# A change to a kernel

A Trainium2 kernel in raw Bass. Each change is traced through the code before it is run; then its result is given, and at the end why.

## The inputs

From the reference program:

~~~python
kernel_name = 'mk_decoder_postln_d2_seqx_r8_5637a0'
~~~

The reference program's inputs, by name, type and shape:

~~~text
x: float32 [32, 64, 128]
ctx_1024: float32 [32, 64, 128]
mask_BxS2_bf1: bool [32, 64]
L0_attn_Wq: float32 [128, 128]
L0_attn_bq: float32 [128]
L0_attn_Wk: float32 [128, 128]
L0_attn_bk: float32 [128]
L0_attn_Wv: float32 [128, 128]
L0_attn_bv: float32 [128]
L0_xattn_Wq: float32 [128, 128]
L0_xattn_bq: float32 [128]
L0_xattn_Wk: float32 [128, 128]
L0_xattn_bk: float32 [128]
L0_xattn_Wv: float32 [128, 128]
L0_xattn_bv: float32 [128]
L0_xattn_Wo: float32 [128, 128]
L0_xattn_bo: float32 [128]
L0_ffn_Wq: float32 [128, 128]
L0_ffn_bq: float32 [128]
L0_ffn_Wk: float32 [128, 128]
L0_ffn_bk: float32 [128]
L0_ffn_Wv: float32 [128, 128]
L0_ffn_bv: float32 [128]
L0_ffn_Wo: float32 [128, 128]
L0_ffn_bo: float32 [128]
L0_ffn_Wg: float32 [128, 8]
L0_ffn_bg: float32 [8]
L0_ffn_W1: float32 [8, 128, 512]
L0_ffn_b1: float32 [8, 512]
L0_ffn_W2: float32 [8, 512, 128]
L0_ffn_b2: float32 [8, 128]
L1_attn_w_qkv: float32 [128, 384]
L1_attn_b_qkv: float32 [384]
L1_attn_w_out: float32 [128, 128]
L1_attn_b_out: float32 [128]
L1_xattn_Wq: float32 [128, 128]
L1_xattn_bq: float32 [128]
L1_xattn_Wk: float32 [128, 128]
L1_xattn_bk: float32 [128]
L1_xattn_Wv: float32 [128, 128]
L1_xattn_bv: float32 [128]
L1_xattn_Wo: float32 [128, 128]
L1_xattn_bo: float32 [128]
L1_xattn_g0: float32 [128]
L1_xattn_b0: float32 [128]
L1_xattn_g1: float32 [128]
L1_xattn_b1: float32 [128]
L1_ffn_router_w: float32 [8, 128]
L1_ffn_w_gate: float32 [8, 256, 128]
L1_ffn_w_up: float32 [8, 256, 128]
L1_ffn_w_down: float32 [8, 128, 256]
~~~

## The kernel

This version passes the check below. Parts that the changes do not touch are left out, as marked.

~~~python
from contextlib import ExitStack
import concourse.bass as bass
from concourse import mybir
F32 = mybir.dt.float32
F16 = mybir.dt.float16
BF16 = mybir.dt.bfloat16
U8 = mybir.dt.uint8
ALU = mybir.AluOpType
ACT = mybir.ActivationFunctionType
AX = mybir.AxisListType.X
P = 128
D = 128
SEQ = 64
BATCH = 32
TOKENS = BATCH * SEQ
CHUNK = 512
TILES = CHUNK // P
SEQS = CHUNK // SEQ
SLOTS = 2
# ... lines 20 to 23 left out
GROUPS = 4
# ... lines 25 to 39 left out
W_MHA = {(m, w): 7 + 4 * m + n for m in range(3) for n, w in enumerate("qkvo")}
# ... lines 41 to 55 left out
C_MHA = {(m, w): 4 + 2 * m + n for m in range(3) for n, w in enumerate("qk")}
C_B1 = 10
C_PART = C_B1 + E * D0
NC = C_PART + 2
# ... lines 60 to 69 left out
def schedule():
# ... lines 71 to 74 left out
    def single(a):
# ... lines 76 to 83 left out
        for s in range(SLOTS):
            yield ("split", ("p", a, s))
            yield ("bank", ("pt", a, s))
        for s in range(SLOTS):
            yield ("bank", ("o", a, s))
            if a:
                yield ("split", ("o", a, s))
# ... lines 91 to 100 stand in the diff
        for i in range(VRING):
            yield ("bank", ("mv", m, i))
        for i in range(n + 3):
            if i < n:
                yield ("bank", ("n", m, i, 0))
                yield ("bank", ("n", m, i, 1))
# ... lines 107 to 127 left out
    def ffn(f):
# ... lines 129 to 136 left out
        for i in range(n + FLAG):
            if i < n:
                yield ("bank", ("up", f, i))
                if f == 1:
                    yield ("bank", ("ga", f, i))
                yield ("ring", ("h", f, i))
# ... lines 143 to 148 stand in the diff
    yield from mha(0)
    yield from tr("x2")
    yield from single(1)
    yield from tr("x3")
    yield from ffn(0)
    yield from tr("x4")
# ... lines 155 to 160 left out
class Signal:
    def __init__(self, sem, steps, inc=1, base=0):
        self.sem, self.steps, self.inc, self.base = sem, list(steps), inc, base
        self.at = {x: n for n, x in enumerate(self.steps)}
    def after(self, it, step):
        return it * (len(self.steps) * self.inc) + (self.base + (self.at[step] + 1) * self.inc)
    def before(self, it, step):
        return it * (len(self.steps) * self.inc) + (self.base + self.at[step] * self.inc)
def build(nc, t):
# ... lines 170 to 180 left out
    ctx = ExitStack()
    with ctx:
        def sb(name, shape, dt):
            return ctx.enter_context(nc.sbuf_tensor(name, shape, dt))
        def sem(name):
            return ctx.enter_context(nc.semaphore(name))
# ... lines 187 to 189 left out
        cb = sb("cb", [P, NC], F32)
# ... lines 191 to 199 left out
        xs = sb("xs", [P, SLOTS, TILES, D], F32)
        ys = sb("ys", [P, SLOTS, TILES, D], F32)
        os_ = ys[:].rearrange("p s t d -> p s (t d)")
        zs = sb("zs", [P, SLOTS, TILES, D], F32)
        qs = zs[:].rearrange("p s t d -> p s (t d)")
        xt = sb("xt", [P, SLOTS, 2, CHUNK], F16)
        ct = sb("ct", [P, SLOTS, 2, CHUNK], F16)
        qh = sb("qh", [P, SLOTS, 2, CHUNK], F16)
# ... lines 208 to 214 stand in the diff
        rden = sb("rden", [P, 2, 256], F32)
        mx = sb("mx", [P, SLOTS, TILES, HEADS], F32)
        mhl = sb("mhl", [P, 2, P], BF16)
        mt = sb("mt", [P, 2, P], BF16)
        amask = sb("amask", [P, SLOTS, CHUNK], BF16)
        kmask8 = sb("kmask8", [P, SLOTS, CHUNK], U8)
# ... lines 221 to 223 left out
        rstd = sb("rstd", [P, SLOTS, TILES], F32)
        sm = sb("sm", [P, SLOTS, 4, TILES], F32)
        gates = sb("gates", [P, SLOTS, TILES, E], F32)
        gw = sb("gw", [P, SLOTS, 12, TILES, E], F32)
        gm = sb("gm", [P, SLOTS, 8, TILES], F32)
        gstack = qstack[:, :, 0].rearrange("p s (t c) -> p s t c", t=TILES)
# ... lines 230 to 238 stand in the diff
        stage_in = [sem(f"stage_in{i}") for i in range(2)]
        rot_done, w_hi, w_lo = sem("rot_done"), sem("w_hi"), sem("w_lo")
        small_prep, pool_prep = sem("small_prep"), sem("pool_prep")
        dve_link = sem("dve_link")
        pool_cleared = sem("pool_cleared")
# ... lines 244 to 250 stand in the diff
        acc_full = [Signal(sem(f"acc_full{b}"), accs[b::2]) for b in range(2)]
        acc_read = [Signal(sem(f"acc_read{b}"), accs[b::2], base=1) for b in range(2)]
        hi = Signal(sem("split_hi"), splits)
        from_sbuf = [x for x in splits if x[0] in ("p", "mo") or x[:2] in (("q", 0), ("k", 0), ("mk", 0))]
        lo = Signal(sem("split_lo"), from_sbuf)
        hidden = [r for r in rings if r[0] == "h"]
        r_hi = Signal(sem("ring_hi"), hidden)
        r_lo = Signal(sem("ring_lo"), rings)
# ... lines 259 to 270 stand in the diff
        v_hi = Signal(sem("v_hi"), [(m, i) for m in range(3) for i in range(n_tiles)])
        den_ln = Signal(sem("den_ln"), halves3)
        den_done = Signal(sem("den_reciprocal"), halves3)
        variance = Signal(sem("variance"), pairs(lns))
        rstd_done = Signal(sem("rstd"), pairs(lns))
        normed = Signal(sem("normalised"), pairs(lns[:2] + ["x1"] + lns[2:]))
        masks_ready = Signal(sem("masks_ready"), range(SLOTS))
        gate_in = Signal(sem("gate_shifted"), pairs(range(2)))
        gate_exp = Signal(sem("gate_exp"), pairs(range(2)))
        gate_stack = Signal(sem("gate_stack"), range(SLOTS))
# ... lines 281 to 285 left out
        def full_sem(name):
            return full_of(name).sem
        def full_value(it, name):
            return full_of(name).after(it, name)
        def read_sem(name):
            return read_of(name).sem
        def read_value(it, name):
            return read_of(name).after(it, name)
# ... lines 294 to 297 left out
        def split_sem(name):
            return lo.sem if name in lo.at else read_sem(name)
        def split_value(it, name):
            return lo.after(it, name) if name in lo.at else read_value(it, name)
        def used_sem(ri):
            r = rings[ri]
            return full_sem(ends[r]) if r in ends else r_used.sem
# ... lines 305 to 310 left out
        def bank_of(name):
            return bank[bank_at[name] % BANKS] if name in bank_at else acc[acc_at[name] % 2]
# ... lines 313 to 327 left out
        def _(sp):
            zf = zs[:].rearrange("p s t d -> p (s t d)")
            yf = ys[:].rearrange("p s t d -> p (s t d)")
            sp.dma_start(kc[:], t["consts"]).then_inc(consts_in, 16)
            sp.dma_start(cb[:], t["col_bias"]).then_inc(consts_in, 16)
            sp.dma_start(r32[:].rearrange("p r c -> p (r c)")[:, 0:NS], t["consts16"]).then_inc(consts_in, 16)
            sp.dma_start(yf[:, 0:1024], t["row_bias"][:, 0:1024]).then_inc(consts_in, 16)
            sp.dma_start(zf[:, 0:NR - 1024], t["row_bias"][:, 1024:NR]).then_inc(consts_in, 16)
            for n, (o, c) in enumerate(pieces):
# ... lines 337 to 369 stand in the diff
            mm = nc.tensor.matmul
            def prod3(out, left, right, first=True, last=True, check=False):
                mm(out, left(0), right(0), start=first, stop=False, skip_group_check=check)
                mm(out, left(0), right(1), start=False, stop=False, skip_group_check=check)
                return mm(out, left(1), right(0), start=False, stop=last, skip_group_check=check)
# ... lines 375 to 378 left out
            def transposed(it, name, src, eye=K_ID):
                pe.wait_ge(free_sem(name), free_value(it, name))
                o = bank_of(name)
                for i in range(TILES):
                    last = nc.tensor.transpose(o[:, i * P:(i + 1) * P], src[:, i, :], kc[:, eye:eye + P])
                last.then_inc(full_sem(name), 1)
            def token_major(it, name, src, s, col, bias, n=D):
# ... lines 386 to 392 left out
                last.then_inc(full_sem(name), 1)
            def feature_major(it, name, col, src, s):
                pe.wait_ge(free_sem(name), free_value(it, name))
                prod3(bank_of(name)[:], weight(col), lambda k: src[:, s, k]).then_inc(full_sem(name), 1)
            def single(it, a, tname):
                for s in range(SLOTS):
                    pe.wait_ge(split_sem(("T", tname, s)), split_value(it, ("T", tname, s)))
# ... lines 400 to 402 left out
                for s in range(SLOTS):
                    pe.wait_ge(split_sem(("k", a, s)), split_value(it, ("k", a, s)))
# ... lines 405 to 408 left out
                    last.then_inc(full_sem(("s", a, s)), 1)
                for s in range(SLOTS):
                    pe.wait_ge(split_sem(("p", a, s)), split_value(it, ("p", a, s)))
# ... lines 412 to 417 left out
                    last.then_inc(full_sem(("pt", a, s)), 1)
                for s in range(SLOTS):
                    pe.wait_ge(read_sem(("pt", a, s)), read_value(it, ("pt", a, s)))
# ... lines 421 to 425 left out
                    last.then_inc(full_sem(("o", a, s)), 1)
                if a:
                    for s in range(SLOTS):
                        pe.wait_ge(split_sem(("o", a, s)), split_value(it, ("o", a, s)))
                        token_major(it, ("wo", a, s), oh, s, W_ONE[a, "o"] * D, R_ONE[a, "o"] * D)
            def mha(it, m, tname):
# ... lines 432 to 444 stand in the diff
                        a0 = (i % TILES) * P + b * SEQ
                        for p in range(2):
                            out = o[64 * p:64 * p + 64, b * 64:(b + 1) * 64]
                            prod3(out, cols(src, s, a0, SEQ), weight(W_MHA[m, "v"] * D + 64 * p, 64), last=False)
                            c = R_MHA[m, "v"] * D + 64 * p
                            last = mm(out, ones_rows[:, 0:SEQ], rb[:, c:c + 64], start=False, stop=True)
                    last.then_inc(full_sem(("mv", m, i)), 1)
                def scores(i):
                    s = i // TILES
                    if i % TILES == 0:
                        pe.wait_ge(k_in[s].sem, k_in[s].after(it, m))
                        pe.wait_ge(q_in[s].sem, q_in[s].after(it, m))
                        if m == 0:
                            pe.wait_ge(masks_ready.sem, masks_ready.after(it, s))
                    for hb in range(2):
                        pe.wait_ge(free_sem(("n", m, i, hb)), free_value(it, ("n", m, i, hb)))
                        o = bank_of(("n", m, i, hb))
                        for gi in range(2):
# ... lines 463 to 469 stand in the diff
                                    last = mm(out, ones_rows[:, 0:SEQ], repeat(amask[:, s, c0:c0 + SEQ], 4), start=False, stop=True)
                        last.then_inc(full_sem(("n", m, i, hb)), 1)
                def maxima_t(i):
                    pe.wait_ge(max_split.sem, max_split.after(it, (m, i)))
                    pe.wait_ge(free_sem(("mt", m, i)), free_value(it, ("mt", m, i)))
                    o = bank_of(("mt", m, i))[:].bitcast(BF16)
                    nc.tensor.transpose(o[:, 0:P], mhl[:, i % 2, :], identb[:]).then_inc(full_sem(("mt", m, i)), 1)
                def scores_t(i):
                    s = i // TILES
                    pe.wait_ge(read_sem(("mt", m, i)), read_value(it, ("mt", m, i)))
                    for b in range(2):
                        c0 = (i % TILES) * P + b * SEQ
                        pe.wait_ge(free_sem(("t", m, i, b)), free_value(it, ("t", m, i, b)))
                        o = bank_of(("t", m, i, b))
# ... lines 484 to 490 stand in the diff
                    h = i // 2
                    name = ("pv", m, h)
                    if i % 2 == 0:
                        pe.wait_ge(free_sem(name), free_value(it, name))
                    pe.wait_ge(read_sem(("mv", m, i)), read_value(it, ("mv", m, i)))
# ... lines 496 to 510 left out
                    if i % 2 == 1:
                        last.then_inc(full_sem(name), 1)
# ... lines 513 to 527 left out
                if m == 2:
                    for s in range(SLOTS):
                        pe.wait_ge(f32_ready.sem, f32_ready.after(it, ("mo", m, s)))
# ... lines 531 to 535 left out
                    pe.wait_ge(split_sem(("T", "o", s) if m == 2 else ("mo", m, s)), split_value(it, ("T", "o", s) if m == 2 else ("mo", m, s)))
                    token_major(it, ("mw", m, s), xt if m == 2 else oh, s, W_MHA[m, "o"] * D, R_MHA[m, "o"] * D)
            def ffn(it, f, tname):
                for s in range(SLOTS):
                    pe.wait_ge(split_sem(("T", tname, s)), split_value(it, ("T", tname, s)))
                    token_major(it, ("g", f, s), xt, s, W_G1 if f else W_G0, None if f else R_G0, E)
                if f == 0:
                    for s in range(SLOTS):
# ... lines 544 to 548 left out
                        last.then_inc(full_sem(("gt", s)), 1)
                        pe.wait_ge(read_sem(("gt", s)), read_value(it, ("gt", s)))
# ... lines 551 to 554 left out
                        last.then_inc(full_sem(("gb", s)), 1)
# ... lines 556 to 558 left out
                for i in range(n + FLAG):
# ... lines 560 to 564 left out
                    if i >= FLAG:
# ... lines 566 to 576 left out
                        if q % inner == inner - 1:
                            last.then_inc(full_sem(name), 1)
                        else:
                            last.then_inc(r_used.sem, 1)
            pe.wait_ge(small_prep, 1)
            pe.wait_ge(pool_prep, 1)
# ... lines 583 to 591 stand in the diff
                    for s in range(SLOTS):
                        pe.wait_ge(normed.sem, normed.after(it, (after, s)))
                        transposed(it, ("T", name, s), src[:, s])
                input_t("x1", xs, "l0")
                mha(it, 0, "x1")
                input_t("x2", xs, "l1")
# ... lines 598 to 607 left out
        def _(act):
            go = nc.scalar.activation
            def split_hi(it, name, dst, bias=None, f32=None):
                if f32 is None:
                    act.wait_ge(full_sem(name), full_value(it, name))
                    f32 = bank_of(name)[:]
                if bias is None:
                    go(dst, f32, ACT.Copy).then_inc(hi.sem, 1)
                else:
                    go(dst, f32, ACT.Identity, bias=cb[:, bias:bias + 1]).then_inc(hi.sem, 1)
            def transposed_hi(it, name, dst):
                for s in range(SLOTS):
                    split_hi(it, ("T", name, s), dst[:, s, 0])
            def single(it, a):
                for s in range(SLOTS):
                    split_hi(it, ("v", a, s), qstack[:, s, 0])
# ... lines 624 to 629 stand in the diff
                for s in range(SLOTS):
                    act.wait_ge(smax.sem, smax.after(it, (a, s)))
                    for i in range(TILES):
                        tile = os_[:, s, i * P:(i + 1) * P]
                        last = go(tile, tile, ACT.Exp, bias=sm[:, s, 1, i:i + 1], scale=ONE_SCALE[a], accum_out=sm[:, s, 2, i:i + 1])
# ... lines 635 to 638 left out
                for s in range(SLOTS):
                    name = ("pt", a, s)
                    act.wait_ge(full_sem(name), full_value(it, name))
                    go(qh[:, s].rearrange("p k t -> p (k t)"), bank_of(name)[:].bitcast(F16), ACT.Copy).then_inc(read_sem(name), 1)
                if a:
                    for s in range(SLOTS):
# ... lines 645 to 654 stand in the diff
                        c = C_MHA[m, "q"]
                        go(qs[:, s], bank_of(("mq", m, s))[:], ACT.Identity, bias=cb[:, c:c + 1])
                    split_hi(it, ("mq", m, s), qh[:, s, 0], bias=C_MHA[m, "q"])
                def place_v(i):
                    name = ("mv", m, i)
                    act.wait_ge(full_sem(name), full_value(it, name))
# ... lines 661 to 667 left out
                for i in range(n_tiles + 3):
                    if 1 <= i <= n_tiles:
                        q = i - 1
                        name = ("mt", m, q)
                        act.wait_ge(full_sem(name), full_value(it, name))
                        if q >= 2:
                            act.wait_ge(full_sem(("t", m, q - 2, 1)), full_value(it, ("t", m, q - 2, 1)))
                        go(mt[:, q % 2, :], bank_of(name)[:].bitcast(BF16)[:, 0:P], ACT.Copy).then_inc(read_sem(name), 1)
                    if 2 <= i < n_tiles + 2:
                        for b in range(2):
                            name = ("t", m, i - 2, b)
                            ri = ring_at[name]
                            act.wait_ge(full_sem(name), full_value(it, name))
# ... lines 681 to 684 left out
                            bias = {"bias": mk_bias[:, s, sq:sq + 1]} if m == 0 else {}
                            go(r32[:, ri % RING, :], bank_of(name)[:], ACT.Exp, scale=MHA_SCALE, **bias)
                            go(rhl[:, ri % RING, 0, :], bank_of(name)[:], ACT.Exp, scale=MHA_SCALE, **bias).then_inc(read_sem(name), 1)
                    if i >= 3 and i - 3 + VRING < n_tiles:
                        place_v(i - 3 + VRING)
                    if i >= 3 and (i - 3) % 2 == 1:
                        h = (i - 3) // 2
                        name = ("pv", m, h)
                        act.wait_ge(full_sem(name), full_value(it, name))
# ... lines 694 to 700 left out
                        act.wait_ge(f32_ready.sem, f32_ready.after(it, ("mo", m, s)))
                        split_hi(it, ("mo", m, s), oh[:, s, 0], f32=os_[:, s])
                else:
                    for s in range(SLOTS):
                        act.wait_ge(full_sem(("ot", s)), full_value(it, ("ot", s)))
                        go(flat(ys, s), bank_of(("ot", s))[:], ACT.Copy).then_inc(read_sem(("ot", s)), 1)
                    transposed_hi(it, "o", xt)
                    for s in range(SLOTS):
                        name = ("mw", m, s)
                        act.wait_ge(full_sem(name), full_value(it, name))
                        go(flat(ys, s), bank_of(name)[:], ACT.Gelu).then_inc(read_sem(name), 1)
                    nc.scalar.preload_act_table_set(EXP_LN)
            def ffn(it, f):
# ... lines 714 to 719 left out
                if f == 0:
                    for s in range(SLOTS):
                        name = ("gt", s)
                        act.wait_ge(full_sem(name), full_value(it, name))
                        go(gtr[:, s], bank_of(name)[:].bitcast(F16)[:, 0:CHUNK], ACT.Copy).then_inc(read_sem(name), 1)
                n = SLOTS * E * (D0, F1)[f]
                for i in range(n + 1):
                    if i < n:
                        ri = ring_at["h", f, i]
                        name = ("ga" if f else "up", f, i)
                        act.wait_ge(full_sem(name), full_value(it, name))
                        act.wait_ge(r_lo.sem, r_lo.after(it, rings[ri - RING]))
                        if f == 0:
                            c = C_B1 + i % (E * D0)
                            go(r32[:, ri % RING, :], bank_of(name)[:], ACT.Relu, bias=cb[:, c:c + 1]).then_inc(read_sem(name), 1)
                        else:
                            go(r32[:, ri % RING, :], bank_of(name)[:], ACT.Silu).then_inc(read_sem(name), 1)
                    if f == 1 and i >= 1:
                        ri = ring_at["h", f, i - 1]
                        act.wait_ge(read_sem(("up", f, i - 1)), read_value(it, ("up", f, i - 1)))
                        act.wait_ge(used_sem(ri - RING), used_value(it, ri - RING))
                        go(rhl[:, ri % RING, 0, :], r32[:, ri % RING, :], ACT.Copy).then_inc(r_hi.sem, 1)
            for n, (o, c) in enumerate(pieces):
                act.wait_ge(stage_in[n % 2], 16 * (n // 2 + 1))
                if n == 0:
                    act.wait_ge(rot_done, 1)
                go(w[:, 0, o:o + c], stage[n % 2][:, 0:c], ACT.Copy).then_inc(w_hi, 1)
# ... lines 747 to 752 stand in the diff
                mha(it, 0)
                transposed_hi(it, "x2", xt)
                single(it, 1)
                transposed_hi(it, "x3", xt)
                ffn(it, 0)
                transposed_hi(it, "x4", xt)
                mha(it, 1)
                transposed_hi(it, "x5", xt)
# ... lines 761 to 766 stand in the diff
            def split_lo(it, name, dst, bias=None, f32=None):
                dve.wait_ge(hi.sem, hi.after(it, name))
                if f32 is not None:
                    v.tensor_tensor(dst[:, 1], f32, dst[:, 0], ALU.subtract).then_inc(lo.sem, 1)
                elif bias is None:
                    v.tensor_tensor(dst[:, 1], bank_of(name)[:], dst[:, 0], ALU.subtract).then_inc(read_sem(name), 1)
                else:
                    v.scalar_tensor_tensor(dst[:, 1], bank_of(name)[:], cb[:, bias:bias + 1], dst[:, 0], ALU.add, ALU.subtract).then_inc(read_sem(name), 1)
# ... lines 775 to 777 left out
            def norm_stats(it, name, s, src):
# ... lines 779 to 782 left out
                dve.sem_inc(aggr_turn, 1)
# ... lines 784 to 787 left out
                v.tensor_scalar(ve[:, s, :], mv[:, s, :, 1], EPS, None, ALU.add).then_inc(variance.sem, 1)
            def norm_apply(it, name, s, src, dst, affine=None):
# ... lines 790 to 792 left out
                if affine is not None:
# ... lines 794 to 796 left out
                    v.tensor_tensor(dst[:, s], dst[:, s], repeat(kc[:, c:c + D], TILES), ALU.mult).then_inc(dve_link, 1)
                    dve.wait_ge(dve_link, link_value(it))
                    last = v.tensor_tensor(dst[:, s], dst[:, s], repeat(kc[:, c + D:c + 2 * D], TILES), ALU.add)
                last.then_inc(normed.sem, 1)
            def residual_norm(it, name, step, res):
                for s in range(SLOTS):
                    dve.wait_ge(full_sem((*step, s)), full_value(it, (*step, s)))
                    sem_ = read_sem((*step, s))
                    v.tensor_tensor(flat(ys, s), bank_of((*step, s))[:], flat(res, s), ALU.add).then_inc(sem_, 1)
                    dve.wait_ge(read_sem((*step, s)), read_value(it, (*step, s)))
# ... lines 807 to 809 left out
            def single(it, a):
# ... lines 811 to 825 left out
                for s in range(SLOTS):
                    name = ("s", a, s)
                    dve.wait_ge(full_sem(name), full_value(it, name))
                    if a == 0:
                        dve.wait_ge(split_sem(("k", a, s)), split_value(it, ("k", a, s)))
                    v.tensor_tensor(tiled(os_[:, s]), tiled(bank_of(name)[:]), repeat(kc[:, K_CROSS:K_CROSS + P], TILES), ALU.add).then_inc(read_sem(name), 1)
                    dve.wait_ge(read_sem(name), read_value(it, name))
                    v.reduce_max(sm[:, s, 0, :], tiled(os_[:, s]), AX).then_inc(dve_link, 1)
                    dve.wait_ge(dve_link, link_value(it))
                    v.tensor_scalar(sm[:, s, 1, :], sm[:, s, 0, :], -ONE_SCALE[a], None, ALU.mult).then_inc(smax.sem, 1)
                for s in range(SLOTS):
# ... lines 837 to 839 left out
                    v.tensor_tensor(tiled(os_[:, s]), tiled(os_[:, s]), spread(sm[:, s, 3, :], P), ALU.mult).then_inc(f32_ready.sem, 1)
# ... lines 841 to 844 left out
                else:
                    for s in range(SLOTS):
                        split_lo(it, ("o", a, s), oh[:, s])
                    for s in range(SLOTS):
                        name = ("wo", a, s)
                        dve.wait_ge(full_sem(name), full_value(it, name))
                        v.tensor_tensor(flat(zs, s), bank_of(name)[:], flat(xs, s), ALU.add).then_inc(read_sem(name), 1)
                        dve.wait_ge(read_sem(name), read_value(it, name))
                        dve.sem_inc(normed.sem, 1)
            def masks(it):
                for s in range(SLOTS):
                    dve.wait_ge(chunk_in[s].sem, chunk_in[s].after(it, "in"))
                    v.tensor_copy(os_[:, s], kmask8[:, s]).then_inc(dve_link, 1)
                    dve.wait_ge(dve_link, link_value(it))
                    v.reduce_max(seq_any[:, s], tiled(os_[:, s], SEQS), AX).then_inc(dve_link, 1)
                    dve.wait_ge(dve_link, link_value(it))
                    v.tensor_tensor(tiled(os_[:, s], SEQS), tiled(os_[:, s], SEQS), spread(seq_any[:, s], SEQ), ALU.subtract).then_inc(dve_link, 1)
                    dve.wait_ge(dve_link, link_value(it))
                    v.tensor_scalar(amask[:, s], os_[:, s], -MASKED / MHA_SCALE, None, ALU.mult)
# ... lines 864 to 880 stand in the diff
                    name = ("mv", m, i)
                    dve.wait_ge(v_hi.sem, v_hi.after(it, (m, i)))
                    for p in range(2):
                        last = v.tensor_tensor(v_dst(i, 1, p), v_src(name, p), v_dst(i, 0, p), ALU.subtract)
                    last.then_inc(read_sem(name), 1)
                def maxima(i):
                    s, ti = i // TILES, i % TILES
                    for hb in range(2):
                        name = ("n", m, i, hb)
                        dve.wait_ge(full_sem(name), full_value(it, name))
                        v.reduce_max(mx[:, s, ti, 8 * hb:8 * hb + 8], tiled(bank_of(name)[:], 8), AX).then_inc(read_sem(name), 1)
                    dve.wait_ge(read_sem(("n", m, i, 1)), read_value(it, ("n", m, i, 1)))
                    if i >= 2:
                        dve.wait_ge(full_sem(("mt", m, i - 2)), full_value(it, ("mt", m, i - 2)))
# ... lines 895 to 899 left out
                for i in range(n_tiles + 3):
# ... lines 901 to 904 left out
                    if i >= 3 and (i - 3) % 2 == 1:
# ... lines 906 to 910 left out
                        v.tensor_tensor(os_[64:128, s, c:c + 256], o[64:128, 256:512], rden[64:128, h % 2, :], ALU.mult).then_inc(read_sem(name), 1)
                        if h % 2 == 1:
                            dve.wait_ge(read_sem(name), read_value(it, name))
                            if m == 2:
                                v.tensor_tensor(os_[:, s], os_[:, s], qs[:, s], ALU.add).then_inc(f32_ready.sem, 1)
                            else:
                                dve.sem_inc(f32_ready.sem, 1)
# ... lines 918 to 922 left out
                for s in range(SLOTS):
                    dve.wait_ge(read_sem(("ot", s)), read_value(it, ("ot", s)))
# ... lines 925 to 928 left out
                for s in range(SLOTS):
                    dve.wait_ge(read_sem(("mw", m, s)), read_value(it, ("mw", m, s)))
                    v.tensor_tensor(flat(ys, s), flat(ys, s), flat(zs, s), ALU.add).then_inc(dve_link, 1)
                    dve.wait_ge(dve_link, link_value(it))
                    norm_stats(it, "lb", s, ys)
                for s in range(SLOTS):
                    norm_apply(it, "lb", s, ys, zs, 2)
# ... lines 936 to 941 stand in the diff
            def gates_dense(it, s):
                name = ("g", 0, s)
                dve.wait_ge(full_sem(name), full_value(it, name))
                lg = bank_of(name)[:, 0:TILES * E].rearrange("p (t e) -> p t e", e=E)
# ... lines 946 to 948 left out
                dve.wait_ge(read_sem(name), read_value(it, name))
                dve.sem_inc(gate_in.sem, 1)
# ... lines 951 to 955 left out
                v.tensor_tensor(gates[:, s], gw[:, s, 1], spread(gm[:, s, 2], E), ALU.mult).then_inc(dve_link, 1)
# ... lines 957 to 963 left out
            def gates_top2(it, s):
                name = ("g", 1, s)
                dve.wait_ge(full_sem(name), full_value(it, name))
# ... lines 967 to 970 left out
                def first_of(vals, top, c, onehot):
                    tt(onehot, vals, spread(top, E), ALU.is_equal).then_inc(dve_link, 1)
                    dve.wait_ge(dve_link, link_value(it))
                    stt(tmp, onehot, -float(E), iota, ALU.mult, ALU.add).then_inc(dve_link, 1)
# ... lines 975 to 1022 left out
            def ffn(it, f):
# ... lines 1024 to 1035 left out
                for i in range(n + FLAG):
# ... lines 1037 to 1047 left out
                    if i >= FLAG and (i - FLAG) % inner == inner - 1:
# ... lines 1049 to 1052 left out
                        src = xs if f and e == 0 else ys
# ... lines 1054 to 1062 left out
            for sig in read + acc_read:
                dve.sem_inc(sig.sem, 1)
# ... lines 1065 to 1068 left out
            def after(ins):
                prep_count[0] += 1
                ins.then_inc(first_links, 1)
                dve.wait_ge(first_links, prep_count[0])
# ... lines 1073 to 1093 left out
            v.tensor_copy(stage[0][:, 0:2 * D], yf[:, 0:2 * D]).then_inc(rot_done, 1)
            dve.wait_ge(rot_done, 1)
            dve.sem_inc(small_prep, 1)
            for n, (o, c) in enumerate(pieces):
                dve.wait_ge(w_hi, n + 1)
                v.tensor_tensor(w[:, 1, o:o + c], stage[n % 2][:, 0:c], w[:, 0, o:o + c], ALU.subtract).then_inc(w_lo, 1)
            with dve.Fori(0, ITERS) as it:
# ... lines 1101 to 1106 stand in the diff
                mha(it, 0)
                transposed_lo(it, "x2", xt)
                single(it, 1)
                transposed_lo(it, "x3", xt)
# ... lines 1111 to 1119 left out
        def _(pool):
# ... lines 1121 to 1125 left out
            def part_lo(it, r):
                ri = ring_at[r] % RING
                if r[0] == "t":
                    pool.wait_ge(read_sem(r), read_value(it, r))
# ... lines 1130 to 1143 left out
            for p in range(2):
                for h in range(VRING):
                    for sq in range(2):
                        for vp in range(2):
                            c = 64 + 32 * p + vp * (4 * VSTEP - VBACK - 64)
                            row = vm[64 * p:64 * p + 64, h, 0, sq, c:c + 4 * (VSTEP + 1)].rearrange("q (g w) -> q g w", g=4)
                            last = g.memset(row[:, :, 0:4 * HD:4], 1.0)
# ... lines 1151 to 1157 stand in the diff
                norms(it, "l1")
                ffn(it, 0)
                norms(it, "l2")
                mha(it, 1)
# ... lines 1162 to 1169 left out
def _arrays(inp):
    import numpy as np
    f = {k: np.asarray(a) for k, a in inp.items()}
    rows = np.empty(D, np.int64)
# ... lines 1174 to 1247 left out
~~~

## The check

Each version is built for the chip and then run in the instruction-level simulator with its race detector on. The run must end, and the outputs must be finite and agree with the reference within bounds. A version can fail by a data race, a semaphore race, a deadlock, NaN or inf, wrong values, a read of memory that it has not written, or a refusal by the build. The simulator fills memory that was never written with NaN and refuses most reads of bytes that still belong to an earlier tile. The race detector takes semaphore waits and drains, with what follows from them, as order. Queue order serves between TensorE's matmuls and transposes, except in the row-tile case below; on another engine it does not order a compute instruction's write after an earlier compute instruction's read, whatever the distance. It also counts as data races, when nothing orders them, two engines on one PSUM bank and 32-partition quadrant, reads included; two matmuls from different row tiles of one tiling mode into one bank and quadrant; and two Pool instructions in which different Q7 cores both read or both write the same 16 partitions, the cores being counted from each operand's start partition. A wait on an engine's compute instruction covers its earlier compute instructions. Most reads of SBUF or PSUM bytes last written under another tensor's name are refused, padding included.

## Change 1, to the kernel above

~~~diff
--- before.py
+++ after.py
@@ -91,10 +91,13 @@
         if a:
             for s in range(SLOTS):
                 yield ("bank", ("wo", a, s))
+    def keys(m, s):
+        yield ("bank", ("mk", m, s))
+        yield ("split", ("mk", m, s))
     def mha(m):
         for s in range(SLOTS):
-            yield ("bank", ("mk", m, s))
-            yield ("split", ("mk", m, s))
+            if m == 1:
+                yield from keys(m, s)
             yield ("bank", ("mq", m, s))
             yield ("split", ("mq", m, s))
         n = SLOTS * TILES
@@ -143,6 +146,9 @@
             if i >= FLAG and (i - FLAG) % inner == 0:
                 yield ("acc", ("y", f, (i - FLAG) // inner))
     yield from tr("c")
+    for s in range(SLOTS):
+        for m in (0, 2):
+            yield from keys(m, s)
     yield from tr("x0")
     yield from single(0)
     yield from tr("x1")
@@ -208,7 +214,7 @@
         kh = sb("kh", [P, SLOTS, 2, CHUNK], F16)
         oh = kh
         qstack = sb("qstack", [P, SLOTS, GROUPS, CHUNK], F16)
-        kstack = sb("kstack", [P, SLOTS, 2, GROUPS * SEQS, 2, SEQ], F16)
+        kstack = sb("kstack", [P, SLOTS, 4, GROUPS * CHUNK], F16)
         vm = sb("vm", [P, VRING, 2, 2, VW], F16)
         r32 = sb("r32", [P, RING, CHUNK], F32)
         rhl = sb("rhl", [P, RING, 2, CHUNK], F16)
@@ -230,9 +236,9 @@
         gtr = qh[:, :, 0]
         bank = [ctx.enter_context(nc.psum_tensor(f"bank{i}", [P, CHUNK], F32)) for i in range(BANKS)]
         acc = [ctx.enter_context(nc.psum_tensor(f"acc{i}", [P, CHUNK], F32)) for i in range(2)]
-        kd = [nc.dram_tensor(f"k_scratch{s}", [P, GROUPS, CHUNK], F16, kind="Internal").ap() for s in range(SLOTS)]
+        kd = [[nc.dram_tensor(f"k_scratch{m}{s}", [P // GROUPS, 2, GROUPS, CHUNK], F16, kind="Internal").ap() for s in range(SLOTS)] for m in range(3)]
         qd = [nc.dram_tensor(f"q_scratch{s}", [P, GROUPS, CHUNK], F16, kind="Internal").ap() for s in range(SLOTS)]
-        stage = [kstack[:, s].rearrange("p v g u t -> p (v g u t)").bitcast(F32) for s in range(SLOTS)]
+        stage = [kstack[:, s].rearrange("p u c -> p (u c)").bitcast(F32) for s in range(SLOTS)]
         SW = GROUPS * 4 * CHUNK // 2
         pieces = [(o, min(SW, NW - o)) for o in range(0, NW, SW)]
         consts_in = sem("consts_in")
@@ -244,7 +250,7 @@
         aggr_turn = sem("aggr_turn")
         prep_link = sem("prep_link")
         pairs = lambda xs_: [(x, s) for x in xs_ for s in range(SLOTS)]
-        chunk_in = [Signal(sem(f"chunk_in{s}"), ["in"], 64) for s in range(SLOTS)]
+        chunk_in = [Signal(sem(f"chunk_in{s}"), ["in"], 48) for s in range(SLOTS)]
         stored = Signal(sem("stored"), range(SLOTS), 16, base=1)
         full = [Signal(sem(f"bank_full{b}"), banks[b::BANKS]) for b in range(BANKS)]
         read = [Signal(sem(f"bank_read{b}"), banks[b::BANKS], base=1) for b in range(BANKS)]
@@ -259,12 +265,16 @@
         ends = {r: (("pv", r[1], r[2] // 2) if r[0] == "t" else ("y", r[1], r[2] // (D0, F1)[r[1]])) for r in rings
                 if (r[0] == "t" and r[2] % 2 and r[3]) or (r[0] == "h" and (r[2] + 1) % (D0, F1)[r[1]] == 0)}
         r_used = Signal(sem("ring_used"), [r for r in rings if r not in ends])
-        f32_ready = Signal(sem("f32_ready"), [(w_, 0, s) for s in range(SLOTS) for w_ in "qk"]
-                           + [(k, m, s) for k, m in (("p", 0), ("mk", 0), ("mo", 0), ("p", 1), ("mo", 1), ("mo", 2)) for s in range(SLOTS)])
+        f32_ready = Signal(sem("f32_ready"), [("mk", 0, s) for s in range(SLOTS)] + [(w_, 0, s) for s in range(SLOTS) for w_ in "qk"]
+                           + [(k, m, s) for k, m in (("p", 0), ("mo", 0), ("p", 1), ("mo", 1), ("mo", 2)) for s in range(SLOTS)])
         smax = Signal(sem("softmax_max"), pairs(range(2)))
         sexp = Signal(sem("softmax_exp"), pairs(range(2)))
-        kq_stored = {x: [Signal(sem(f"{x}_stored{s}"), range(3), 64) for s in range(SLOTS)] for x in "kq"}
+        k_stored = [[Signal(sem(f"k_stored{m}{s}"), range(1), 32) for s in range(SLOTS)] for m in range(3)]
+        q_stored = [Signal(sem(f"q_stored{s}"), range(3), 64) for s in range(SLOTS)]
         k_in = [Signal(sem(f"k_stacked{s}"), range(3), 64) for s in range(SLOTS)]
+        k_back = Signal(sem("k_back"), range(SLOTS), 32)
+        zs_free = Signal(sem("context_used"), range(SLOTS), base=1)
+        ctx_in = [Signal(sem(f"ctx_in{s}"), ["in"], 16) for s in range(SLOTS)]
         q_in = [Signal(sem(f"q_stacked{s}"), range(3), 16) for s in range(SLOTS)]
         halves3 = [(m, h) for m in range(3) for h in range(n_tiles // 2)]
         max_split = Signal(sem("max_split"), [(m, i) for m in range(3) for i in range(n_tiles)])
@@ -337,33 +347,65 @@
                 if n >= 2:
                     sp.wait_ge(w_lo, n - 1)
                 sp.dma_start(stage[n % 2][:, 0:c], t["weights"][:, o:o + c]).then_inc(stage_in[n % 2], 16)
+            sp.sem_inc(zs_free.sem, 1)
             sp.sem_inc(stored.sem, 1)
             sp.wait_ge(small_prep, 1)
             with sp.Fori(0, ITERS) as it:
+                sp.wait_ge(zs_free.sem, zs_free.before(it, 0))
+                for s in range(SLOTS):
+                    base = it * (SLOTS * CHUNK) + s * CHUNK
+                    sp.dma_start(zs[:, s], t["ctx"][bass.ds(base, CHUNK), :].rearrange("(t p) d -> p t d", p=P)).then_inc(ctx_in[s].sem, 16)
                 sp.wait_ge(stored.sem, stored.before(it, 0))
                 for s in range(SLOTS):
                     base = it * (SLOTS * CHUNK) + s * CHUNK
-                    sp.dma_start(xs[:, s], t["x"][bass.ds(base, CHUNK), :].rearrange("(t p) d -> p t d", p=P)).then_inc(chunk_in[s].sem, 16)
-                    sp.dma_start(zs[:, s], t["ctx"][bass.ds(base, CHUNK), :].rearrange("(t p) d -> p t d", p=P)).then_inc(chunk_in[s].sem, 16)
                     sp.dma_start(kmask8[:, s], t["mask_row"][:, bass.ds(base, CHUNK)].broadcast_to([P, CHUNK])).then_inc(chunk_in[s].sem, 16)
                     sp.dma_start(mk8[:, s], t["mask_cols"][:, bass.ds(it * (SLOTS * SEQS) + s * SEQS, SEQS)]).then_inc(chunk_in[s].sem, 16)
+                    sp.dma_start(xs[:, s], t["x"][bass.ds(base, CHUNK), :].rearrange("(t p) d -> p t d", p=P)).then_inc(chunk_in[s].sem, 16)
+                def store_k(m, src, s):
+                    for a in range(2):
+                        sp.dma_start(kd[m][s][:, a], src[:, s, a]).then_inc(k_stored[m][s].sem, 16)
+                def store_q(s):
+                    view = qd[s].rearrange("(ui a b) g t -> a b ui g t", a=2, b=2)
+                    for b in range(2):
+                        for a in range(2):
+                            sp.dma_start(view[a, b], qh[:, s, b]).then_inc(q_stored[s].sem, 16)
+                def stack_k(m, s):
+                    rows = kd[m][s].rearrange("ui a g t -> (ui a) (g t)")
+                    for u in range(4):
+                        src = rows[16 * u:16 * u + 16].unsqueeze(1).broadcast_to([16, 2, GROUPS * CHUNK])
+                        sp.dma_start(kstack[32 * u:32 * u + 32, s, u], src).then_inc(k_in[s].sem, 16)
+                def stack_q(s):
+                    sp.dma_start(qstack[:, s], qd[s]).then_inc(q_in[s].sem, 16)
+                for s in range(SLOTS):
+                    for m, src in ((0, kh), (2, qh)):
+                        sp.wait_ge(split_sem(("mk", m, s)), split_value(it, ("mk", m, s)))
+                        store_k(m, src, s)
+                for s in range(SLOTS):
+                    sp.wait_ge(k_stored[0][s].sem, k_stored[0][s].after(it, 0))
+                    stack_k(0, s)
                 for m in range(3):
-                    for s in range(SLOTS):
-                        for x, src, dst in (("k", kh, kd), ("q", qh, qd)):
-                            sp.wait_ge(split_sem(("m" + x, m, s)), split_value(it, ("m" + x, m, s)))
-                            view = dst[s].rearrange("(ui a b) g t -> a b ui g t", a=2, b=2)
+                    if m == 2:
+                        for s in range(SLOTS):
+                            name = ("t", 1, TILES * (s + 1) - 1, 1)
+                            sp.wait_ge(full_sem(name), full_value(it, name))
+                            sp.wait_ge(k_stored[2][s].sem, k_stored[2][s].after(it, 0))
+                            stack_k(2, s)
+                        for s in range(SLOTS):
+                            sp.wait_ge(full_sem(("mw", 1, s)), full_value(it, ("mw", 1, s)))
                             for a in range(2):
-                                for b in range(2):
-                                    sp.dma_start(view[a, b], src[:, s, a if x == "k" else b]).then_inc(kq_stored[x][s].sem, 16)
-                        sp.wait_ge(kq_stored["k"][s].sem, kq_stored["k"][s].after(it, m))
-                        for u in range(4):
-                            sp.dma_start(kstack[32 * u:32 * u + 32, s, u // 2, :, u % 2, :], kd[s][32 * u:32 * u + 32].rearrange("r g (s k) -> r (g s) k", k=SEQ)).then_inc(k_in[s].sem, 16)
-                        sp.wait_ge(kq_stored["q"][s].sem, kq_stored["q"][s].after(it, m))
-                        sp.dma_start(qstack[:, s], qd[s]).then_inc(q_in[s].sem, 16)
-                for s in range(SLOTS):
-                    base = it * (SLOTS * CHUNK) + s * CHUNK
-                    sp.wait_ge(normed.sem, normed.after(it, ("l5", s)))
-                    sp.dma_start(t["out"][bass.ds(base, CHUNK), :].rearrange("(t p) d -> p t d", p=P), xs[:, s]).then_inc(stored.sem, 16)
+                                sp.dma_start(kh[:, s, a], kd[2][s][:, a]).then_inc(k_back.sem, 16)
+                    for s in range(SLOTS):
+                        if m == 1:
+                            sp.wait_ge(split_sem(("mk", m, s)), split_value(it, ("mk", m, s)))
+                            store_k(m, kh, s)
+                        sp.wait_ge(split_sem(("mq", m, s)), split_value(it, ("mq", m, s)))
+                        store_q(s)
+                    for s in range(SLOTS):
+                        if m == 1:
+                            sp.wait_ge(k_stored[1][s].sem, k_stored[1][s].after(it, 0))
+                            stack_k(1, s)
+                        sp.wait_ge(q_stored[s].sem, q_stored[s].after(it, m))
+                        stack_q(s)
             sp.wait_ge(stored.sem, stored.before(ITERS, 0))
         @block.tensor
         def _(pe):
@@ -432,13 +474,14 @@
                 src_kv = xt if m == 1 else ct
                 for s in range(SLOTS):
                     pe.wait_ge(split_sem(("T", tname, s)), split_value(it, ("T", tname, s)))
-                    feature_major(it, ("mk", m, s), W_MHA[m, "k"] * D, src_kv, s)
+                    if m == 1:
+                        feature_major(it, ("mk", m, s), W_MHA[m, "k"] * D, xt, s)
                     feature_major(it, ("mq", m, s), W_MHA[m, "q"] * D, xt, s)
                 def values_of(i):
                     s = i // TILES
                     src = kh if m == 2 else src_kv
                     if m == 2:
-                        pe.wait_ge(split_sem(("mk", m, s)), split_value(it, ("mk", m, s)))
+                        pe.wait_ge(k_back.sem, k_back.after(it, s))
                     pe.wait_ge(free_sem(("mv", m, i)), free_value(it, ("mv", m, i)))
                     o = bank_of(("mv", m, i))
                     for b in range(2):
@@ -463,7 +506,7 @@
                             for b in range(2):
                                 c0 = (i % TILES) * P + b * SEQ
                                 g = 2 * hb + gi
-                                keys = kstack[:, s, :, g * SEQS + c0 // SEQ].rearrange("p v u k -> p v (u k)")
+                                keys = kstack[:, s, :, g * CHUNK + c0:g * CHUNK + c0 + SEQ]
                                 out = o[b * SEQ:(b + 1) * SEQ, gi * 256:(gi + 1) * 256]
                                 last = mm(out, qstack[:, s, g, c0:c0 + SEQ], keys, start=True, stop=m > 0)
                                 if m == 0:
@@ -484,7 +527,7 @@
                         for j in range(PAIRS):
                             vp, g = j // 4, j % 4
                             out = o[:, j * SEQ:(j + 1) * SEQ]
-                            mm(out, kstack[:, s, vp, g * SEQS + c0 // SEQ].rearrange("p u k -> p (u k)"), qstack[:, s, g, c0:c0 + SEQ], start=True, stop=False)
+                            mm(out, kstack[:, s, 2 * vp:2 * vp + 2, g * CHUNK + c0:g * CHUNK + c0 + SEQ], qstack[:, s, g, c0:c0 + SEQ], start=True, stop=False)
                             last = mm(out, negsel[:, j, :], mt[:, i % 2, b * SEQ:(b + 1) * SEQ], start=False, stop=True)
                         last.then_inc(full_sem(("t", m, i, b)), 1)
                 def attend(i):
@@ -583,9 +626,14 @@
             pe.wait_ge(w_lo, len(pieces))
             with pe.Fori(0, ITERS) as it:
                 for s in range(SLOTS):
+                    pe.wait_ge(ctx_in[s].sem, ctx_in[s].after(it, "in"))
+                    transposed(it, ("T", "c", s), zs[:, s])
+                for s in range(SLOTS):
+                    pe.wait_ge(split_sem(("T", "c", s)), split_value(it, ("T", "c", s)))
+                    for m in (0, 2):
+                        feature_major(it, ("mk", m, s), W_MHA[m, "k"] * D, ct, s)
+                for s in range(SLOTS):
                     pe.wait_ge(chunk_in[s].sem, chunk_in[s].after(it, "in"))
-                    transposed(it, ("T", "c", s), zs[:, s])
-                for s in range(SLOTS):
                     transposed(it, ("T", "x0", s), xs[:, s])
                 single(it, 0, "x0")
                 def input_t(name, src, after):
@@ -624,6 +672,8 @@
                     for x, dst, f32 in (("q", qh, qs), ("k", kh, os_)):
                         if a == 0:
                             act.wait_ge(f32_ready.sem, f32_ready.after(it, (x, 0, s)))
+                            stacked = k_stored[2 if x == "q" else 0][s]
+                            act.wait_ge(stacked.sem, stacked.after(it, 0))
                             split_hi(it, (x, a, s), dst[:, s, 0], f32=f32[:, s])
                         else:
                             split_hi(it, (x, a, s), dst[:, s, 0], bias=C_ONE[a, x])
@@ -645,10 +695,7 @@
                         split_hi(it, ("o", a, s), oh[:, s, 0])
             def mha(it, m):
                 for s in range(SLOTS):
-                    if m == 0:
-                        act.wait_ge(f32_ready.sem, f32_ready.after(it, ("mk", 0, s)))
-                        split_hi(it, ("mk", m, s), kh[:, s, 0], f32=qs[:, s])
-                    else:
+                    if m == 1:
                         split_hi(it, ("mk", m, s), kh[:, s, 0], bias=C_MHA[m, "k"])
                     if m == 2:
                         act.wait_ge(full_sem(("mq", m, s)), full_value(it, ("mq", m, s)))
@@ -747,6 +794,10 @@
             with act.Fori(0, ITERS) as it:
                 nc.scalar.preload_act_table_set(EXP_LN)
                 transposed_hi(it, "c", ct)
+                for s in range(SLOTS):
+                    act.wait_ge(f32_ready.sem, f32_ready.after(it, ("mk", 0, s)))
+                    split_hi(it, ("mk", 0, s), kh[:, s, 0], f32=qs[:, s])
+                    split_hi(it, ("mk", 2, s), qh[:, s, 0], bias=C_MHA[2, "k"])
                 transposed_hi(it, "x0", xt)
                 single(it, 0)
                 transposed_hi(it, "x1", xt)
@@ -761,6 +812,10 @@
                 mha(it, 2)
                 transposed_hi(it, "x6", xt)
                 ffn(it, 1)
+                for s in range(SLOTS):
+                    base = it * (SLOTS * CHUNK) + s * CHUNK
+                    act.wait_ge(normed.sem, normed.after(it, ("l5", s)))
+                    act.dma_start(t["out"][bass.ds(base, CHUNK), :].rearrange("(t p) d -> p t d", p=P), xs[:, s]).then_inc(stored.sem, 16)
         @block.vector
         def _(dve):
             v = nc.vector
@@ -864,17 +919,19 @@
                     v.tensor_tensor(mk_bias[:, s], mk8[:, s], seq_any[:, s], ALU.subtract).then_inc(dve_link, 1)
                     dve.wait_ge(dve_link, link_value(it))
                     v.tensor_scalar(mk_bias[:, s], mk_bias[:, s], -MASKED, None, ALU.mult).then_inc(masks_ready.sem, 1)
+            def context_keys(it):
+                for s in range(SLOTS):
+                    name = ("mk", 0, s)
+                    dve.wait_ge(full_sem(name), full_value(it, name))
+                    c = C_MHA[0, "k"]
+                    v.scalar_tensor_tensor(qs[:, s], bank_of(name)[:], cb[:, c:c + 1], kmask8[:, s], ALU.add, ALU.mult).then_inc(read_sem(name), 1)
+                    dve.wait_ge(read_sem(name), read_value(it, name))
+                    dve.sem_inc(f32_ready.sem, 1)
+                    split_lo(it, name, kh[:, s], f32=qs[:, s])
+                    split_lo(it, ("mk", 2, s), qh[:, s], bias=C_MHA[2, "k"])
             def mha(it, m):
                 for s in range(SLOTS):
-                    if m == 0:
-                        name = ("mk", 0, s)
-                        dve.wait_ge(full_sem(name), full_value(it, name))
-                        c = C_MHA[0, "k"]
-                        v.scalar_tensor_tensor(qs[:, s], bank_of(name)[:], cb[:, c:c + 1], kmask8[:, s], ALU.add, ALU.mult).then_inc(read_sem(name), 1)
-                        dve.wait_ge(read_sem(name), read_value(it, name))
-                        dve.sem_inc(f32_ready.sem, 1)
-                        split_lo(it, name, kh[:, s], f32=qs[:, s])
-                    else:
+                    if m == 1:
                         split_lo(it, ("mk", m, s), kh[:, s], bias=C_MHA[m, "k"])
                     split_lo(it, ("mq", m, s), qh[:, s], bias=C_MHA[m, "q"])
                 def place_v(i):
@@ -936,6 +993,7 @@
                     dve.wait_ge(normed.sem, normed.after(it, ("lb", s)))
                     v.tensor_tensor(flat(ys, s), flat(zs, s), flat(xs, s), ALU.add).then_inc(dve_link, 1)
                     dve.wait_ge(dve_link, link_value(it))
+                    dve.sem_inc(zs_free.sem, 1)
                     norm_stats(it, "l4", s, ys)
                 for s in range(SLOTS):
                     norm_apply(it, "l4", s, ys, xs)
@@ -1101,6 +1159,7 @@
                 links[0] = 0
                 masks(it)
                 transposed_lo(it, "c", ct)
+                context_keys(it)
                 transposed_lo(it, "x0", xt)
                 single(it, 0)
                 transposed_lo(it, "x1", xt)
@@ -1151,7 +1210,7 @@
                 last.then_inc(pool_cleared, 1)
                 pool.wait_ge(pool_cleared, 2 + p)
             pool.wait_ge(w_lo, len(pieces))
-            g.memset(kstack[:].rearrange("p s v g u t -> p (s v g u t)"), 0.0).then_inc(pool_prep, 1)
+            g.memset(kstack[:].rearrange("p s u c -> p (s u c)"), 0.0).then_inc(pool_prep, 1)
             with pool.Fori(0, ITERS) as it:
                 norms(it, "l0")
                 mha(it, 0)
~~~

### Trace

1. The diff in order.
 - schedule: `keys(m, s)`; banks/splits `mk` for m=0,2 move between `tr("c")` and `tr("x0")`, m=1 stays.
 - `kstack` becomes [P, 2, 4, 2048] F16; `kd` becomes three scratches per slot, [32, 2, 4, 512]; `stage` is re-viewed.
 - `chunk_in` 64 to 48; `f32_ready` reordered; new `k_stored`, `q_stored`, `k_back`, `zs_free`, `ctx_in`.
 - SP: early ctx load, split stores, broadcast stacking, reload of `kh` for m=2; output store leaves.
 - PE: early `mk`, `k_back` wait, new key indices.
 - ACT: early splits, `k_stored` waits, output DMA.
 - DVE: `context_keys`, `zs_free` increment. Pool: memset view.

2. Sizes. Old `kstack` per slot: 2\*32\*2\*64 = 8192 elements. New: 4\*2048 = 8192. Bytes and `stage` length are unchanged, so no space sum is needed. The Pool memset still covers every element.

3. Does the broadcast stacking place the same values? Before, partition 4ui+2a+b held row ui, part a. Now `rows` has row 2ui+a. For u=1, r=5, the destination partition is 37 and the source row is 16+2=18, so ui=9, a=0. Old partition 37 = 4\*9+0+1 gives ui=9, a=0, b=1. Equal. The last one, u=3, r=31, is row 63: ui=31, a=1, also equal. The destination is `kstack[32u:32u+32, s, u]`, with partitions in dim 0 only, and a source may repeat.

4. Do the matmul indices follow? `keys` is [P,4,64] at column g\*512+c0, giving 256 columns in order u,k, as before in v,u,k. The transposed form takes `2 * vp:2 * vp + 2`, 2\*64 = 128 stationary columns as [P,2,64] with step 2048. The contents match. A two-level free pattern on the stationary side is an ordinary element step within the partition; the builder's view of it is not printed. The off-diagonal blocks stay zero, as every DMA writes only block u on partitions 32u to 32u+31.

5. Counts. `chunk_in[s]` receives kmask8, mk8 and xs: 3\*16 = 48. `ctx_in[s]` receives one: 16. `k_stored[m][s]` receives two: 32. `q_stored[s]` receives four: 64. `k_in[s]` receives four per m: 64. `k_back` receives two per slot: 32 per step. All totals agree.

6. Is zs free at the early load? `sp.wait_ge(zs_free.sem, zs_free.before(it, 0))` asks 1 at it=0, met by `sp.sem_inc`; at it=1 it asks 3, after both DVE increments in mha(2). Each follows a `dve_link` wait covering the read of zs. Printed `ffn` lines use xs and ys; the rest are left out. xs, kmask8 and mk8 still wait for `stored.before(it, 0)` = 32it+1, which needs both ACT output DMAs. These wait for `normed` l5, so xs is complete.

7. Does `context_keys` overwrite ctx too soon? qs aliases zs. DVE writes qs[:, s] after full `mk` 0, and PE transposed both zs slots before that. DVE read `kmask8` only after `masks` waited on `chunk_in`. The later f32 query write to qs comes after DVE's `split_lo` wait on `hi`, covering ACT's read; DVE's own earlier read is covered through PE's wait on the x0 split and the full that follows. Closed.

8. Do the projections of single(0) hit kh or qh while SP stores them? ACT waits `k_stored[2 if x == "q" else 0][s]` before the hi half, and DVE's lo half waits `hi`. SP stores mk 0 from kh and mk 2 from qh, so the mapping is right. Nobody else writes these halves in between.

9. Order of new steps across engines. Schedule, PE, ACT and DVE all run mk(0,0), mk(2,0), mk(0,1), mk(2,1). `f32_ready` has mk 0 for both slots first, matching DVE. PE needs ctx for them. SP stores follow their splits, then k_stored, then stack. No cycle appears.

10. `kstack` reuse for m=2: `name = ("t", 1, TILES * (s + 1) - 1, 1)` is t(1,3,1) for slot 0 and t(1,7,1) for slot 1, the last readers of each. Scores for the same i are earlier on PE. Ordered. The stack for m=1 follows mk 1, which is after all m=0 reads on PE.

11. The reload of kh. SP runs: wait full mw(1,0); DMA kh[:,0,0], +16; DMA kh[:,0,1], +16; wait full mw(1,1); DMA kh[:,1,0], +16; DMA kh[:,1,1], +16. All four increment the one semaphore `k_back`. The kh readers of each slot are finished, so the overwrite is sound. The reader is PE: `pe.wait_ge(k_back.sem, k_back.after(it, s))`, asking 32 for slot 0 and 64 for slot 1 at it=0; at it=1, 96 and 128.

12. Can the 32 come from other increments than slot 0's pair? Between the slot 0 and slot 1 issues, SP waits only for mw(1,1), a PE matmul that does not depend on the reload. No wait on `k_back` stands on SP. Thus engine increments of slot 1's pair can help fill the 32 with kh[:,0,1] still in flight. Partial engine increments can mix likewise. The Trainium skill on DMA states that completion is not FIFO per issuing engine and that two in-flight DMAs sharing a semaphore can satisfy a wait early, asking for one semaphore per in-flight slot.

13. Does anything else order slot 0's landing before PE's first `values_of`? PE has waited for the T inputs of m=2, none of which depend on this reload. SP's later `q_stored` waits belong to other DMAs. Nothing closes it. The other new Signals do not share this shape: `ctx_in`, `k_stored` and `q_stored` are per slot, and `zs_free` is waited on only at the full total; nor do the old `k_in`, which is per slot, and `stored`, which is waited on only at the full total.

14. Ranking. Arithmetic, layout and buffer lifetimes hold on the printed lines. The intermediate wait on `k_back` is ambiguous by structure, each iteration, and does not depend on luck for a detector that compares possible increments. The unordered read of kh is the same fault's consequence; the wait itself is met first. The forecast is a semaphore race at PE's slot 0 wait on `k_back`.

Verdict before the run: it fails with a semaphore race (chance of passing: 10 in 100).

### Result

The version was refused by the build.

~~~text
AssertionError: matmul: the stationary operand (lhsT) lowers to [[16384, 128], [2048, 2], [1, 64]], which must be a [K, M] pattern with exactly one free dimension (got 3 dims including the partition dim); slice or rearrange lhsT so its free dims merge (the compiler back end: "RHS AP can only have one free dimension")
  line 410, in build: @block.tensor
  line 644, in _: mha(it, 0, "x1")
  line 566, in mha: scores_t(i - 2)
  line 530, in scores_t: mm(out, kstack[:, s, 2 * vp:2 * vp + 2, g * CHUNK + c0:g * CHUNK + c0 + SEQ], qstack[:, s, g, c0:c0 + SEQ], start=True, stop=False)
~~~

## Trying a fix

The message refuses the stationary operand of scores_t. Its [16384, 128] is the partition dimension (2 slots * 4 * 2048), [2048, 2] the two u blocks and [1, 64] the keys. The old "p u k -> p (u k)" merged because u and k were adjacent; the new kstack shape puts 2048 elements between u blocks. Moving operands may keep several dimensions, so scores is untouched. A repair needs a flat 64-column stationary slice: compute each u half into output partitions 64u to 64u+63, with negsel halved likewise, so each half is a complete start/stop group. This keeps the new layout and its broadcast DMAs. Independently, steps 11 and 12 establish the shared k_back race; a semaphore per slot closes it.

~~~diff
--- before.py
+++ after.py
@@ -273,5 +273,5 @@
         q_stored = [Signal(sem(f"q_stored{s}"), range(3), 64) for s in range(SLOTS)]
         k_in = [Signal(sem(f"k_stacked{s}"), range(3), 64) for s in range(SLOTS)]
-        k_back = Signal(sem("k_back"), range(SLOTS), 32)
+        k_back = [Signal(sem(f"k_back{s}"), ["in"], 32) for s in range(SLOTS)]
         zs_free = Signal(sem("context_used"), range(SLOTS), base=1)
         ctx_in = [Signal(sem(f"ctx_in{s}"), ["in"], 16) for s in range(SLOTS)]
@@ -394,5 +394,5 @@
                             sp.wait_ge(full_sem(("mw", 1, s)), full_value(it, ("mw", 1, s)))
                             for a in range(2):
-                                sp.dma_start(kh[:, s, a], kd[2][s][:, a]).then_inc(k_back.sem, 16)
+                                sp.dma_start(kh[:, s, a], kd[2][s][:, a]).then_inc(k_back[s].sem, 16)
                     for s in range(SLOTS):
                         if m == 1:
@@ -482,5 +482,5 @@
                     src = kh if m == 2 else src_kv
                     if m == 2:
-                        pe.wait_ge(k_back.sem, k_back.after(it, s))
+                        pe.wait_ge(k_back[s].sem, k_back[s].after(it, "in"))
                     pe.wait_ge(free_sem(("mv", m, i)), free_value(it, ("mv", m, i)))
                     o = bank_of(("mv", m, i))
@@ -527,7 +527,8 @@
                         for j in range(PAIRS):
                             vp, g = j // 4, j % 4
-                            out = o[:, j * SEQ:(j + 1) * SEQ]
-                            mm(out, kstack[:, s, 2 * vp:2 * vp + 2, g * CHUNK + c0:g * CHUNK + c0 + SEQ], qstack[:, s, g, c0:c0 + SEQ], start=True, stop=False)
-                            last = mm(out, negsel[:, j, :], mt[:, i % 2, b * SEQ:(b + 1) * SEQ], start=False, stop=True)
+                            for u in range(2):
+                                out = o[u * SEQ:(u + 1) * SEQ, j * SEQ:(j + 1) * SEQ]
+                                mm(out, kstack[:, s, 2 * vp + u, g * CHUNK + c0:g * CHUNK + c0 + SEQ], qstack[:, s, g, c0:c0 + SEQ], start=True, stop=False)
+                                last = mm(out, negsel[:, j, u * SEQ:(u + 1) * SEQ], mt[:, i % 2, b * SEQ:(b + 1) * SEQ], start=False, stop=True)
                         last.then_inc(full_sem(("t", m, i, b)), 1)
                 def attend(i):
~~~

Every stationary slice now has one free dimension of 64. Each half's start clears only its own two quadrants and its negsel product follows at once; the last matmul still signals the bank. Each k_back semaphore receives 32 per iteration and its wait asks for the full total. SBUF and PSUM sizes stay; one semaphore is added. The risks are the left-out shape of negsel, likely 128 columns per pair, and a further fault behind the refused build. Chance of passing: 77 in 100.

The patched version passed the check.

The pass confirms that the build accepts flat 64-column stationary slices and that the four edits together check clean; it was not run on a chip. The patch cures the refusal and keeps the new layout, giving up the single 128-column product: each `j` now takes four matmuls instead of two. The `k_back` split adds no order beyond each slot's own full count, but no run tested it alone, so that race is argued, not shown. That `negsel` has 128 columns per pair rested on a left-out declaration; the pass bears it out.

## Why change 1 failed

The deciding rule comes from the message: lhsT must be a `[K, M]` pattern with exactly one free dimension, and the assertion is raised while the matmul is being built. Two free dimensions, the inner one with step 1, merge only if the outer step equals the length of the inner run, here 64 elements. Before the change, `u` and `k` were the last two dimensions of `kstack`, with steps 64 and 1, so the flattened slice was one run of 128.

On a chip. The build refuses this version, so no program exists and nothing reaches a chip.

The trace in hindsight. Step 4 went wrong. It reached the deciding operand, worked out "[P,2,64] with step 2048", and closed it with "A two-level free pattern on the stationary side is an ordinary element step within the partition". It assumed that the stationary operand may be as free as other operands.

The replaced code gave the warning. `keys`, the moving operand, kept two free dimensions through `"p v u k -> p v (u k)"`, while the stationary operand was flattened by `"p u k -> p (u k)"`. The new slice drops that flattening, and no view can restore it over the new layout.

Step 14's ranking fell with it, because a refused build comes before any semaphore wait. The `k_back` hazard of steps 11 to 13 was never run by itself. By the code it stands: slot 1's increments are ordered neither after PE's wait for slot 0 nor after the increments which that wait counts. The patched version does not have it, since each `k_back[s]` is waited on at its full 32 per iteration.

To carry over. When a buffer that feeds a matmul's lhsT is laid out anew, write the slice as step and count pairs and confirm that the free dimensions merge into one; here that needed an outer step equal to the inner run of 64.
